# A change to a kernel

A Trainium2 kernel in raw Bass. Each change is traced through the code before it is run; then its result is given, and at the end why.

## The inputs

From the reference program:

~~~python
kernel_name = 'mk_pixart_seq_d2_seqx_r4_3214d6'
~~~

The reference program's inputs, by name, type and shape:

~~~text
x: float32 [32, 128, 256]
cond_1024: float32 [32, 256]
ctx_1024: float32 [32, 128, 256]
mask_BxS2_bf0: bool [32, 128]
L0_xcond_ada_w: float32 [256, 1536]
L0_xcond_ada_b: float32 [1536]
L0_xcond_qkv_w: float32 [256, 768]
L0_xcond_qkv_b: float32 [768]
L0_xcond_sa_proj_w: float32 [256, 256]
L0_xcond_sa_proj_b: float32 [256]
L0_xcond_q_w: float32 [256, 256]
L0_xcond_q_b: float32 [256]
L0_xcond_kv_w: float32 [256, 512]
L0_xcond_kv_b: float32 [512]
L0_xcond_ca_proj_w: float32 [256, 256]
L0_xcond_ca_proj_b: float32 [256]
L0_xcond_fc1_w: float32 [256, 1024]
L0_xcond_fc1_b: float32 [1024]
L0_xcond_fc2_w: float32 [1024, 256]
L0_xcond_fc2_b: float32 [256]
L1_xcond_ln1_w: float32 [512, 256]
L1_xcond_ln1_b: float32 [512]
L1_xcond_ln2_w: float32 [512, 256]
L1_xcond_ln2_b: float32 [512]
L1_xcond_ln3_w: float32 [512, 256]
L1_xcond_ln3_b: float32 [512]
L1_xcond_qkv_w: float32 [768, 256]
L1_xcond_sa_out_w: float32 [256, 256]
L1_xcond_q_w: float32 [256, 256]
L1_xcond_k_w: float32 [256, 256]
L1_xcond_v_w: float32 [256, 256]
L1_xcond_ca_out_w: float32 [256, 256]
L1_xcond_ffn_w1: float32 [1024, 256]
L1_xcond_ffn_b1: float32 [1024]
L1_xcond_ffn_w2: float32 [256, 1024]
L1_xcond_ffn_b2: float32 [256]
~~~

## The kernel

This version passes the check below. Parts that the changes do not touch are left out, as marked.

~~~python
import itertools
from contextlib import ExitStack
import numpy as np
import concourse.bass as bass
from concourse import mybir
F32 = mybir.dt.float32
F32R = mybir.dt.float32r
BF16 = mybir.dt.bfloat16
U8 = mybir.dt.uint8
U32 = mybir.dt.uint32
ALU = mybir.AluOpType
ACT = mybir.ActivationFunctionType
AX = mybir.AxisListType
P = 128
B, N, D, H = 32, 128, 256, 16
HD = D // H
DF = 4 * D
CT = D // P
FT = DF // P
GB = 4
NG = B // GB
GN = GB * N
# ... lines 23 to 31 left out
W_QKV = 0
W_Q = W_QKV + CT * 3 * D
W_KV = W_Q + CT * D
W_F1 = W_KV + CT * 2 * D
W_F2 = W_F1 + CT * DF
# ... lines 37 to 46 stand in the diff
ACT_UNIT, ACT_MOD = 0, 0
DVE_KEYS, DVE_SWAP, DVE_OUT = 1, 1, 0
POOL_ROTATE = 1
KEYS_LAG = 3
FIRST_STATS, FIRST_Z, FIRST_LNT = -12, -11, -10
# ... lines 52 to 54 left out
MOD_AT = (-13, -6, 19)
UNITS = [("k", SELF, 0), ("q", SELF, 0), ("k", SELF, 1), ("q", SELF, 1), ("v", SELF, 0), ("v", SELF, 1),
         ("k", CROSS, 0), ("v", CROSS, 0), ("k", CROSS, 1), ("q", CROSS, 0), ("v", CROSS, 1), ("q", CROSS, 1)]
ROPED = [unit for unit in UNITS if unit[0] != "v"]
UNIT_STEPS = ((-6, -5, -3, 2, 3, 4, 6, 7, 11, 14, 16, 18),
# ... lines 60 to 91 stand in the diff
STEPS = range(-PERIOD, (GROUPS - 1) * PERIOD + LAST + 1)
CHUNK_AT = {(NG - 1, 11): 0, (NG - 1, 29): 1, (NG, 11): 2, (NG, 29): 3}
SPLIT_AT = {(NG - 1, 14): 0, (NG, 3): 1, (NG, 18): 2, (NG + 1, 3): 3}
HEADS_OUT_AT = {(NG - 1, 17): SELF, (NG, 9): CROSS}
def batch_at(step, lag):
    for s, start in enumerate(START):
        b, r = divmod(step - start - lag, 2)
        if r == 0 and 0 <= b < GB:
# ... lines 100 to 102 left out
def closes(group, s):
    return s == SELF or group == GROUPS - 1
def score_at(group, step):
    for s, start in enumerate(START):
        for b, h in itertools.product(range(GB), range(2)):
            if step == start + max(2 * b + h, int(opens(group, s))):
                yield s, b, h
def turned_score_at(group, step):
    for s, start in enumerate(START):
        for b, h in itertools.product(range(GB), range(2)):
            if step == start + AT_EXP + min(2 * b + h, 2 * GB - 1 - int(closes(group, s))):
                yield s, b, h
def first_at(step, start):
    if 0 <= step - start < GB:
        yield step - start
def normed_at(step, lag, first):
    for s, b in batch_at(step, lag):
        yield s + 1, b
    for b in first_at(step, first):
        yield 0, b
# ... lines 123 to 136 stand in the diff
               if (step + d * PERIOD, place, d) < here]
    if not earlier:
        return None
    (_, _, d), stage, m = max(earlier)
    return d, stage, m
def build_blocks(nc, a, x_mid, gates_dram, out):
    ctx = ExitStack()
    with ctx:
        def sb(name, shape, dt=F32):
            return ctx.enter_context(nc.sbuf_tensor(name, shape, dt))
# ... lines 147 to 150 left out
        def chunk(c):
            return slice(CHUNKS[c], CHUNKS[c + 1])
# ... lines 153 to 164 left out
        bias_rows = sb("bias_rows", [P, 4, D])
        bias_v = sb("bias_v", [P, 2, CT])
        bias_cols = sb("bias_cols", [P, 8 + 2 * FT])
# ... lines 168 to 185 left out
        stats = sb("stats", [P, 3, GB, 6])
        mean_var = sb("mean_var", [P, 3, GB, 2])
        var_eps = sb("var_eps", [P, 3, GB])
        rstd = sb("rstd", [P, 3, GB])
        z = sb("z", [P, 4, D])
        ln3_w = sb("ln3_w", [P, CT, 2 * D])
        xt = sb("xt", [P, 3, CT, N])
        xt_hi = sb("xt_hi", [P, CT, GN], F32R)
        xt_lo = sb("xt_lo", [P, CT, GN], F32R)
        xm_hi = sb("xm_hi", [P, CT, GN], F32R)
        xm_lo = sb("xm_lo", [P, CT, GN], F32R)
        ctxt = sb("ctxt", [P, CT, GN])
        ctx_hi = sb("ctx_hi", [P, CT, GN], F32R)
        ctx_lo = sb("ctx_lo", [P, CT, GN], F32R)
        q_t = [sb(f"q_t{s}", [P, CT, GN]) for s in range(2)]
        k_t = [sb(f"k_t{s}", [P, CT, 2, GN]) for s in range(2)]
        v_pad = [sb(f"v_pad{s}", [P, GB, V_ROW]) for s in range(2)]
        neg_max = sb("neg_max", [P, 2, P])
        q_less = sb("q_less", [P, 2, CT, 2, N])
        probs_t = [sb(f"probs_t{n}", [P, ROWS, SLOTS, N]) for n in range(2)]
        mix_blocks = sb("mix_blocks", [P, SLOTS * N])
        rden = sb("rden", [P, H])
        head_blocks = sb("head_blocks", [P, D])
# ... lines 209 to 218 stand in the diff
            return late_gate if group == NG - 1 else side[:, 1]
        rotated = side[:].rearrange("p a b c -> p (a b c)").rearrange("p (a w n) -> p a w n", a=2, w=2)
        raw, rot = rotated[:, 0], rotated[:, 1]
        spare = [k_t[0][:].rearrange("p t e n -> p (t e n)"),
                 probs_t[0][:].rearrange("p r x n -> p (r x n)"),
                 probs_t[1][:].rearrange("p r x n -> p (r x n)"),
                 k_t[1][:].rearrange("p t e n -> p (t e n)")]
        stage = [spare[c][:, 0:CHUNKS[c + 1] - CHUNKS[c]] for c in range(4)]
# ... lines 227 to 230 left out
        gate_rows = delta_m[0:B].rearrange("p a c -> p (a c)")
        lnw = [w.rearrange("p b c -> p (b c)").rearrange("p (t n) -> p t n", t=CT) for w in (side[:, 1], x2)] + [ln3_w[:]]
        score = bank_pair("score")
        score_t = bank_pair("score_t")
        p_mix = bank("p_mix")
# ... lines 236 to 245 stand in the diff
            return score if closes(group, s) and b == GB - 1 and h == 1 else score_t
        p_mod = score[:, 0]
        p_gate = p_bias = p_mod_ff = p_mod_ln = p_out
        c_loaded = sem("c_loaded")
# ... lines 250 to 259 left out
        mod_step = sem("mod_step")
# ... lines 261 to 275 left out
        bias_added = sem("bias_added")
# ... lines 277 to 293 left out
        exps_made = sem("exps_made")
# ... lines 295 to 303 left out
        up_full = sem("up_full")
        gelu_made = sem("gelu_made")
        hid_hi_made = sem("hid_hi_made")
        hid_lo_made = sem("hid_lo_made")
        hid_used = sem("hid_used")
        out_moved = sem("out_moved")
# ... lines 310 to 314 left out
        x_loaded = [sem(f"x_loaded{b}") for b in range(GB)]
# ... lines 316 to 323 left out
        xt_hi_made = [sem(f"xt_hi_made{k}") for k in range(3)]
        xt_lo_made = [sem(f"xt_lo_made{k}") for k in range(3)]
# ... lines 326 to 331 left out
        def layer_of(group):
            return group // NG
        def around(group, *uses):
            return {d: uses[layer_of(group + d) % len(uses)] for d in (-1, 0, 1) if 0 <= group + d < GROUPS}
        def attended(eng, group, j):
            eng.wait_ge(x_updated if layer_of(group) == 0 else y_moved, group * 8 + j + 1)
        def unit_moved(eng, group, n):
            kind, s, half = UNITS[n]
# ... lines 340 to 342 left out
            elif layer_of(group) == 1:
                eng.wait_ge(raw_made, (group - NG) * len(ROPED) + ROPED.index(UNITS[n]) + 1)
# ... lines 345 to 352 left out
        def _(sp):
            ada_w = a["L0_xcond_ada_w"].rearrange("(t p) n -> t p n", p=P)
            sp.dma_start(cond[:], a["condT"].rearrange("(t p) b -> p t b", p=P)).then_inc(cond_loaded, 16)
            for b in range(GB):
                sp.dma_start(x_new[:, b, :], a["x"][b * N:(b + 1) * N, :]).then_inc(x_loaded[b], 16)
# ... lines 358 to 377 left out
            def load_x(group, b):
                src, row = (a["x"], group * GN) if layer_of(group) == 0 else (x_mid, (group - NG) * GN)
                if layer_of(group) == 1:
                    sp.wait_ge(stored, 16 * (GATE_STORES + group - NG + 1))
                sp.dma_start(x_new[:, b, :], src[row + b * N:row + (b + 1) * N, :]).then_inc(x_loaded[b], 16)
# ... lines 383 to 389 left out
            def store_x(group):
# ... lines 391 to 393 left out
                sp.dma_start(dst[row:row + GN, :].rearrange("(b p) c -> p b c", p=P), x2).then_inc(stored, 16)
            def body():
                for t in STEPS:
                    for group, step in live(t):
                        if step == (-PERIOD if group != NG + 1 else -10) and group:
                            sp.wait_ge(ctx_lo_made, group)
                            if group == NG + 1:
                                sp.wait_ge(gated_ff, NG * 4)
# ... lines 402 to 424 left out
                        if layer_of(group) == 0 and step == 24:
                            if group == NG - 1:
                                sp.wait_ge(ctx_lo_made, NG + 1)
# ... lines 428 to 435 left out
                        if (group, step) in HEADS_OUT_AT:
                            s = HEADS_OUT_AT[group, step]
                            sp.wait_ge(projected, NG * 8 - 4 if s == SELF else NG * 8)
# ... lines 439 to 444 left out
            load_weights(0, 2, stage, w_loaded)
# ... lines 446 to 448 left out
            sp.dma_start(bias_rows[:], a["bias_rows"].partition_broadcast(P)).then_inc(rows_loaded, 16)
            load_heads_out(0, SELF)
            load_heads_out(0, CROSS)
            load_weights(0, 3, stage, w_loaded)
# ... lines 453 to 456 left out
            sp.wait_ge(stored, 16 * (GATE_STORES + GROUPS))
        @block.tensor
        def _(pe):
            def product(dst, lhs, rhs, first, last, shared=False):
                pe.matmul(dst, lhs[1], rhs[0], start=first, stop=False, skip_group_check=shared)
                pe.matmul(dst, lhs[0], rhs[1], start=False, stop=False, skip_group_check=shared)
                return pe.matmul(dst, lhs[0], rhs[0], start=False, stop=last, skip_group_check=shared)
            def w(col, kt, stride, lo, width):
                c = col + kt * stride + lo
                return w_hi[:, c:c + width], w_lo[:, c:c + width]
# ... lines 467 to 472 stand in the diff
                    pe.wait_ge(mix_moved, (group + d) * 8 + m + 1)
                elif stage == "norm":
                    pe.wait_ge(ln_moved[m // GB], (group + d) * 4 + m % GB + 1)
                elif stage == "max":
                    pe.wait_ge(queries_less[1], (group + d) * 8 + m + 1)
                elif stage == "proj":
# ... lines 479 to 481 left out
            def turn_z(group, k, b):
                pe.wait_ge(z_made[k], group * 4 + b + 1)
                bank_free(group, "norm", 4 * k + b)
                for c in range(CT):
                    mm = pe.transpose(p_norm[:, c * P:(c + 1) * P], z[:, z_slot(k, b), c * P:(c + 1) * P], ident[:])
                mm.then_inc(z_turned[k], 1)
            def first_units(group, unit):
                kind, s, half = unit
                if group == 0 and unit == UNITS[0]:
                    pe.wait_ge(w_hi_made, 1)
                    pe.wait_ge(w_lo_dve, 1)
                elif group == 0 and (kind, s, half) == ("k", CROSS, 0):
# ... lines 494 to 501 left out
            def make_unit(group, n):
                kind, s, half = UNITS[n]
# ... lines 504 to 507 left out
                else:
                    pe.wait_ge(xt_hi_made[s], group * 4 + 2 * half + 2)
                    pe.wait_ge(xt_lo_made[s], group * 4 + 2 * half + 2)
                    hi, lo = xt_hi, xt_lo
                bank_free(group, "unit", n)
                col, stride, at = {("k", SELF): (W_QKV, 3 * D, D), ("q", SELF): (W_QKV, 3 * D, 0),
                                   ("v", SELF): (W_QKV, 3 * D, 2 * D), ("k", CROSS): (W_KV, 2 * D, 0),
                                   ("v", CROSS): (W_KV, 2 * D, D), ("q", CROSS): (W_Q, D, 0)}[kind, s]
                for part in range(2):
                    for c in range(CT):
                        if kind == "v":
                            cols = slice((2 * half + part) * N, (2 * half + part + 1) * N)
                            lhs, rhs = (hi[:, c, cols], lo[:, c, cols]), w(col, c, stride, at, D)
                        else:
                            cols = slice(half * HALF, (half + 1) * HALF)
                            lhs, rhs = w(col, c, stride, at + part * P, P), (hi[:, c, cols], lo[:, c, cols])
                        mm = product(p_unit[:, part * HALF:(part + 1) * HALF], lhs, rhs, c == 0, c == CT - 1)
                mm.then_inc(unit_full, 1)
            def rows(r):
                return slice(32 * r, 32 * r + 32)
            def scores(group, s, b, h):
                if b % 2 == 0 and h == 0:
                    half = b // 2
                    pe.wait_ge(keys_low, group * 4 + 2 * s + half + 1)
# ... lines 532 to 538 stand in the diff
                elif b == 0 and opens(group, s):
                    pe.wait_ge(exps_made, group * 16 + 2 * j)
                else:
                    pe.wait_ge(max_made, group * 16 + 2 * j + h - int(opens(group, s) and b == 1 and h == 0))
                masked = layer_of(group) == 0 and s == CROSS
                tokens = slice(b * N, (b + 1) * N)
                if masked:
                    if b == 0 and h == 0:
                        pe.wait_ge(mask_made, group + 1)
                    for r in (2 * h, 2 * h + 1):
                        mask = mask_row[rows(r), tokens].unsqueeze(1).broadcast_to([32, SLOTS, N])
                        pe.matmul(score_banks(group, s, b, h)[:, r % 2].rearrange("p (x n) -> p x n", x=SLOTS), ones_row[rows(r), :], mask,
                                  start=True, stop=False, skip_group_check=True)
                def products(t):
                    for r in (2 * h, 2 * h + 1):
                        mm = pe.matmul(score_banks(group, s, b, h)[:, r % 2, t * 2 * N:(t + 1) * 2 * N].rearrange("p (e n) -> p e n", e=2),
                                       q_t[s][rows(r), t, tokens], k_t[s][rows(r), t, :, tokens],
                                       start=not masked, stop=True, skip_group_check=masked)
                    if t == CT - 1:
                        mm.then_inc(scored, 1)
                return products
            def turned_scores(group, s, b, h):
                j = 4 * s + b
                pe.wait_ge(queries_less[0], group * 8 + j + 1)
                if not (opens(group, s) and b + h == 0) and not (closes(group, s) and b == GB - 1 and h == 1):
                    pe.wait_ge(exps_made, group * 16 + 2 * j + h)
                tokens = slice(b * N, (b + 1) * N)
                def products(part):
# ... lines 567 to 570 left out
                    for r in (2 * h, 2 * h + 1):
                        mm = pe.matmul(turned_banks(group, s, b, h)[:, r % 2, x * N:(x + 1) * N], k_t[s][rows(r), t, e, tokens],
                                       q_less[rows(r), j % 2, t, e, :], start=True, stop=True)
                    if part == SLOTS - 1:
                        mm.then_inc(scored_t, 1)
# ... lines 576 to 590 left out
            def turn_max(group, j):
                pe.wait_ge(max_made, group * 16 + 2 * j + 2)
                bank_free(group, "max", j)
                pe.transpose(p_max[:, 0:P], neg_max[:, j % 2, :], ident[:]).then_inc(max_turned, 1)
            def mix_values(group, s, b):
                j = 4 * s + b
                pe.wait_ge(exps_made, group * 16 + 2 * j + 2)
                pe.wait_ge(values_made, group * 4 + j // 2 + 1)
                bank_free(group, "mix", j)
                for x in range(SLOTS):
                    for r in range(ROWS):
                        at = VW * (4 * x + r)
                        mm = pe.matmul(mix_by_slot[rows(r), x // 2, x % 2], v_pad[s][:, b, at:at + 32],
                                       probs_t[j % 2][:, r, x, :].rearrange("p (q i) -> p q i", i=32),
                                       start=True, stop=True, tile_position=(0, 32 * r))
                mm.then_inc(mixed, 1)
            def project(group, s, b):
                j = 4 * s + b
                pe.wait_ge(heads_moved, group * 8 + j + 1)
                if group % NG == 0 and b == 0:
                    pe.wait_ge(w_out_loaded[s], 16 * (layer_of(group) + 1))
                bank_free(group, "proj", j)
# ... lines 613 to 656 stand in the diff
                    if t == GATES_AT:
                        gate_products()
                    elif t == MOD_FF_AT:
                        pe.wait_ge(gates_made, 1)
                        modulation((4, 3), p_mod_ff, 0)
                    elif t == MOD_LN_AT:
                        pe.wait_ge(bias_added, 1)
                        modulation_ln()
                    elif t == BIAS_AT:
# ... lines 666 to 676 left out
                    for group, step in live(t):
                        for kind, n in MLP_AT[layer_of(group)].get(step, ()):
                            if kind == "up":
# ... lines 680 to 692 left out
            def modulation(chunks, bank, at):
                for n, (chunk, o) in enumerate(itertools.product(chunks, range(CT))):
                    for c in range(CT):
                        mm = pe.matmul(bank[:, (at + n) * B:(at + n + 1) * B],
                                       ada[c][:, chunk * D + o * P:chunk * D + (o + 1) * P], silu[:, c, :],
                                       start=(c == 0), stop=(c == CT - 1))
                mm.then_inc(mod_full, 1)
            def gate_products():
                pe.wait_ge(ada_rest_loaded, 16 * CT)
                for g, chunk in enumerate((2, 5)):
                    for c in range(CT):
                        mm = pe.matmul(p_gate[0:B, g * D:(g + 1) * D], silu[:, c, :],
                                       ada[c][:, chunk * D:(chunk + 1) * D], start=(c == 0), stop=(c == CT - 1))
                mm.then_inc(mod_full, 1)
            def modulation_ln():
                pe.wait_ge(ln_loaded, 16 * 3)
                for n, (k, half, o) in enumerate(itertools.product(range(3), range(2), range(CT))):
                    for c in range(CT):
                        mm = pe.matmul(p_mod_ln[:, n * B:(n + 1) * B],
                                       lnw[k][:, c, half * D + o * P:half * D + (o + 1) * P], cond[:, c, :],
                                       start=(c == 0), stop=(c == CT - 1))
                mm.then_inc(mod_full, 1)
            def bias_products():
                pe.wait_ge(mod_step, 3)
                pe.wait_ge(bias_spread, 1)
                for s in range(2):
                    pe.wait_ge(w_out_loaded[s], 16)
                    for t in range(CT):
                        mm = pe.matmul(p_bias[:, s * D:(s + 1) * D], bias_v_wide[:, s, t, :], w_out[:, s, t, :],
                                       start=(t == 0), stop=(t == CT - 1))
                mm.then_inc(bias_turned, 1)
# ... lines 724 to 729 left out
        def _(act):
            def rows_used(group, k, half):
                if k == 1:
                    act.wait_ge(unit_full, group * len(UNITS) + UNITS.index(("v", SELF, half)) + 1)
# ... lines 734 to 740 stand in the diff
                    act.wait_ge(xt_lo_made[k], group * 4 + b)
                if b == 0:
                    act.wait_ge(mod_copied[k], group + 1)
                if b % 2 == 0:
                    rows_used(group, k, b // 2)
                for c in range(CT):
                    op = act.activation(xt[:, k, c, :], p_norm[:, c * P:(c + 1) * P], ACT.Identity,
                                        scale=mod_now[k][:, c, b:b + 1], bias=mod_now[k][:, 2 + c, b:b + 1])
                op.then_inc(ln_moved[k], 1)
                act.wait_ge(ln_moved[k], group * 4 + b + 1)
                dst = xm_hi if k == 2 else xt_hi
                act.copy(dst[:, :, b * N:(b + 1) * N], xt[:, k, :, :]).then_inc(xt_hi_made[k], 1)
            def move_unit(group, n):
                unit = UNITS[n]
                kind, s, half = unit
                m = 2 * s + half
                cols = slice(half * HALF, (half + 1) * HALF)
                if kind == "k" and half == 0:
                    if group == 0:
                        act.wait_ge(w_lo_dve, 1 if s == SELF else 3)
                    elif group == NG:
                        act.wait_ge(w_new_lo, 1 if s == SELF else 2)
                    elif group == NG + 1:
# ... lines 764 to 773 left out
                if kind == "v":
                    dst = v_pad[s][:, 2 * half:2 * half + 2, 0:H * VW].rearrange("p b (h w) -> p b h w", h=H)[:, :, :, 0:HD]
                    act.copy(dst, p_unit[:].rearrange("p (b h d) -> p b h d", b=2, h=H)).then_inc(values_made, 1)
                elif layer_of(group) == 1:
                    if m or not (group == NG):
                        if kind == "q":
                            act.wait_ge(queries_made, group * 4 + m)
                        else:
                            act.wait_ge(keys_summed, (group - NG) * 4 + m)
                    elif kind == "k":
                        act.wait_ge(gated_sa, NG * 4)
                        act.wait_ge(gated_ff, NG * 4 - 4)
                    act.activation(raw[:, int(kind == "q"), :], p_unit[:], ACT.Copy,
                                   scale=SCALE if kind == "q" else 1.0).then_inc(raw_made, 1)
                elif kind == "q":
                    for t in range(CT):
                        op = act.activation(q_t[s][:, t, cols], p_unit[:, t * HALF:(t + 1) * HALF],
                                            ACT.Identity, scale=SCALE, bias=bias_cols[:, 4 + 2 * s + t:5 + 2 * s + t])
                    op.then_inc(queries_made, 1)
                else:
                    for t in range(CT):
                        op = act.activation(k_t[s][:, t, 0, cols], p_unit[:, t * HALF:(t + 1) * HALF], ACT.Identity,
                                            scale=head_mask[:, 0:1], bias=key_bias[:, 0, 2 * s + t:2 * s + t + 1])
                    op.then_inc(keys_low, 1)
            def low_keys(group, unit):
                _, s, half = unit
                act.wait_ge(keys_summed, (group - NG) * 4 + 2 * s + half + 1)
                for t in range(CT):
# ... lines 802 to 817 stand in the diff
                act.wait_ge(scored_t, group * 16 + 2 * j + h + 1)
                if h == 0 and not (group == 0 and j < 2):
                    act.wait_ge(mixed, group * 8 + j - 1)
                if h == 0 and j < 2 and group == 0:
# ... lines 822 to 824 left out
                if layer_of(group) == 0 and s == CROSS:
                    op = act.activation(dst, src, ACT.Exp, bias=mask_now[:, b:b + 1])
                else:
                    op = act.activation(dst, src, ACT.Exp)
                op.then_inc(exps_made, 1)
# ... lines 830 to 834 left out
            def new_weights(at):
                c = SPLIT_AT[at]
                if c == 0:
                    act.wait_ge(unit_full, (NG - 1) * len(UNITS) + UNITS.index(("v", SELF, 1)) + 1)
# ... lines 839 to 847 stand in the diff
                for t in STEPS:
                    if t in FIRST_HI_AT:
                        split_weights(FIRST_HI_AT[t])
                    for group, step in live(t):
# ... lines 852 to 855 left out
                    for group, step in live(t):
                        for n in GELU_AT[layer_of(group)].get(step, ()):
                            gelu(group, n)
                    for group, step in live(t):
                        if layer_of(group) == 1 and step in KEYS_AT:
# ... lines 861 to 864 left out
                    for group, step in live(t):
                        if step == PRIME_GELU:
                            act.activation(primed[:], cond[:, 0, 0:1], ACT.Gelu)
                        elif step == PRIME_EXP[layer_of(group)]:
# ... lines 869 to 881 left out
            def split_weights(c):
                act.wait_ge(w_loaded[c], 16 * len(WEIGHTS[0][c]))
                act.copy(w_hi[:, chunk(c)], stage[c]).then_inc(w_hi_made, 1)
# ... lines 885 to 887 left out
        def _(dve):
# ... lines 889 to 898 left out
            def normalise(group, k, b):
# ... lines 900 to 903 left out
                dve.tensor_scalar(z[:, z_slot(k, b), :], src[:, b, :], mean_var[:, k, b, 0:1], rstd[:, k, b:b + 1],
                                  ALU.subtract, ALU.mult).then_inc(z_made[k], 1)
# ... lines 906 to 913 left out
            def swap(group, unit):
                kind, s, half = unit
# ... lines 916 to 919 left out
                dve.wait_ge(raw_made, (group - NG) * len(ROPED) + ROPED.index(unit) + 1)
                dve.sem_inc(dve_held, 1)
                dve.stream_shuffle(rot[:, which, :], raw[:, which, :], SWAP).then_inc(swapped, 1)
            def high_keys(group, unit):
                _, s, half = unit
                dve.wait_ge(keys_summed, (group - NG) * 4 + 2 * s + half + 1)
# ... lines 926 to 938 left out
            def less_max(group, s, b):
# ... lines 940 to 943 left out
                for e in range(2):
                    dve.scalar_tensor_tensor(q_less[:, j % 2, :, e, :],
                                             p_max[:, 0:N].unsqueeze(1).broadcast_to([P, CT, N]),
                                             head_mask[:, 1 - e:2 - e], q_t[s][:, :, b * N:(b + 1) * N],
                                             ALU.mult, ALU.add).then_inc(queries_less[e], 1)
            def turn_blocks(group, j):
# ... lines 950 to 952 left out
                dve.transpose(mix_blocks[:], p_mix[:]).then_inc(mix_moved, 1)
# ... lines 954 to 966 left out
            def take_output(group, j):
                b = j % 4
                dve.wait_ge(projected, group * 8 + j + 1)
                if layer_of(group) == 1:
                    dst, src = (x, x_new[:]) if j < 4 else (x2, x)
                    if group == NG and j == 0:
                        dve.wait_ge(x_updated, NG * 8)
                    if j == 4 and not (group == 0):
                        dve.wait_ge(stored, group * 16 + 16 * GATE_STORES)
                    dve.tensor_tensor(dst[:, b, :], p_proj[:, 0:D], src[:, b, :], ALU.add).then_inc(y_moved, 1)
                else:
                    if not (group == 0 and j < 2):
# ... lines 979 to 997 stand in the diff
                at = (0, 5, 9)[k]
                dve.tensor_copy(mod_now[k][:], mod[:, at:at + 4, bass.ds(group * GB, GB)]).then_inc(mod_copied[k], 1)
            def make_masks(group):
                dve.wait_ge(mask_loaded, group * 16 + 16)
                if not (group == 0):
                    dve.wait_ge(scored, group * 16)
                    dve.wait_ge(exps_made, group * 16)
                dve.tensor_scalar(mask_row[:], mask_u8[:], MASKED / 32, None, ALU.mult)
                dve.tensor_copy(mask_now[:], mask_all[:, bass.ds(group * GB, GB)]).then_inc(mask_made, 1)
            def new_low_weights(at):
                c = SPLIT_AT[at]
                dve.wait_ge(w_new_hi, c + 1)
                dve.tensor_tensor(w_lo[:, chunk(c)], new_stage[c], w_hi[:, chunk(c)].bitcast(F32), ALU.subtract)\
                   .then_inc(w_new_lo, 1)
            def body():
                for t in STEPS:
# ... lines 1014 to 1016 left out
                    elif t == GATES_AT:
                        dve.wait_ge(rows_loaded, 32)
                        dve.wait_ge(mod_full, 2)
                        dve.tensor_tensor(gate_rows, p_gate[0:B, :], gate_bias, ALU.add).then_inc(gates_made, 1)
                    elif t == MOD_FF_AT:
                        modulation(0, 2, 3, p_mod_ff[:, 0:4 * B], bias_mod[:, 4:8], 1)
                    elif t == BIAS_AT:
                        dve.wait_ge(bias_turned, 1)
                        dve.tensor_tensor(bias_rows[:, 0:2, :].rearrange("p s n -> p (s n)"),
                                          bias_rows[:, 0:2, :].rearrange("p s n -> p (s n)"), p_bias[:], ALU.add)\
                           .then_inc(bias_added, 1)
# ... lines 1028 to 1089 left out
            dve.tensor_scalar(silu_tmp[:], silu_tmp[:], 1.0, None, ALU.add).then_inc(silu_step, 1)
# ... lines 1091 to 1095 left out
            dve.tensor_scalar(bias_cols[:, 4:8], bias_cols[:, 4:8], SCALE, None, ALU.mult).then_inc(ready, 1)
            for e in range(2):
                for t in range(CT):
                    dve.tensor_scalar(key_bias[:, e].rearrange("p (s t) -> p t s", t=CT)[:, t],
                                      bias_cols[:, 0:4].rearrange("p (s t) -> p t s", t=CT)[:, t],
                                      head_mask[:, e:e + 1], one_row[:, e, t:t + 1], ALU.mult, ALU.add).then_inc(ready, 1)
            dve.tensor_scalar(mask_all[:], mask_cols_u8[:], MASKED, None, ALU.mult).then_inc(ready, 1)
            dve.tensor_copy(bias_v_wide, bias_v[:].unsqueeze(3).broadcast_to([P, 2, CT, P])).then_inc(bias_spread, 1)
            dve.wait_ge(ready, 16)
            def modulation(layer, k, full, src, bias, n):
                row = 0 if k == 0 else 1 + 4 * k
                dve.wait_ge(mod_full, full)
                dve.tensor_tensor(mod[:, row:row + 4, layer * B:(layer + 1) * B],
                                  src.rearrange("p (m b) -> p m b", m=4),
                                  bias.unsqueeze(2).broadcast_to([P, 4, B]), ALU.add).then_inc(mod_step, 1)
                dve.wait_ge(mod_step, 2 * n + 1)
                scales = mod[:, row:row + 2, layer * B:(layer + 1) * B]
                dve.tensor_scalar(scales, scales, 1.0, None, ALU.add).then_inc(mod_step, 1)
                dve.wait_ge(mod_step, 2 * n + 2)
# ... lines 1115 to 1120 left out
        def _(pool):
# ... lines 1122 to 1128 left out
            def split_xt(group, k, b):
                pool.wait_ge(xt_hi_made[k], group * 4 + b + 1)
                cols = slice(b * N, (b + 1) * N)
                hi, lo = (xm_hi, xm_lo) if k == 2 else (xt_hi, xt_lo)
                pool.tensor_tensor(lo[:, :, cols], xt[:, k], hi[:, :, cols].bitcast(F32), ALU.subtract)\
                    .then_inc(xt_lo_made[k], 1)
            def add_output(group, j):
# ... lines 1136 to 1150 left out
                pool.tensor_tensor(dst[:, b, :], src[:, b, :], delta[:, j % 2, :], ALU.add).then_inc(x_updated, 1)
            def add_hidden_output(group, b):
                pool.wait_ge(out_moved, group * 4 + b + 1)
# ... lines 1154 to 1159 left out
                pool.tensor_tensor(x2[:, b, :], x2[:, b, :], delta_m[:, b % 2, :], ALU.add).then_inc(x_done, 1)
            def rotate(group, unit):
                kind, s, half = unit
# ... lines 1163 to 1182 left out
                pool.tensor_tensor(dst, near, turned, ALU.add).then_inc(signal, 1)
            def split_ctx(group):
                pool.wait_ge(ctx_hi_made, group + 1)
                pool.tensor_tensor(ctx_lo[:], ctxt[:], ctx_hi[:].bitcast(F32), ALU.subtract).then_inc(ctx_lo_made, 1)
# ... lines 1187 to 1229 left out
    half = HD // 2
# ... lines 1231 to 1234 left out
def kernel(**inputs):
# ... lines 1236 to 1238 left out
    cols = lambda v: v.reshape(-1, P).T
# ... lines 1240 to 1294 left out
~~~

## The check

Each version is built for the chip and then run in the instruction-level simulator with its race detector on. The run must end, and the outputs must be finite and agree with the reference within bounds. A version can fail by a data race, a semaphore race, a deadlock, NaN or inf, wrong values, a read of memory that it has not written, or a refusal by the build. The simulator fills memory that was never written with NaN and refuses most reads of bytes that still belong to an earlier tile. The race detector takes semaphore waits and drains, with what follows from them, as order. Queue order serves between TensorE's matmuls and transposes, except in the row-tile case below; on another engine it does not order a compute instruction's write after an earlier compute instruction's read, whatever the distance. It also counts as data races, when nothing orders them, two engines on one PSUM bank and 32-partition quadrant, reads included; two matmuls from different row tiles of one tiling mode into one bank and quadrant; and two Pool instructions in which different Q7 cores both read or both write the same 16 partitions, the cores being counted from each operand's start partition. A wait on an engine's compute instruction covers its earlier compute instructions. Most reads of SBUF or PSUM bytes last written under another tensor's name are refused, padding included.

## Change 1, to the kernel above

~~~diff
--- before.py
+++ after.py
@@ -37,10 +37,9 @@
 W_ALL = W_F2 + FT * D
 CHUNKS = (W_QKV, W_Q, W_F1, W_F2, W_ALL)
 HALF = GN // 2
-HIDDEN = 2 * FT
-HID_SLOTS = 4
+HID_SLOTS, LOW_SLOTS, UP_BANKS = 3, 2, 2
 PERIOD = 26
-CROSS_FROM = 16
+CROSS_FROM = 18
 GROUPS = LAYERS * NG
 START = (0, CROSS_FROM)
 AT_TURN_MAX, AT_EXP, AT_MIX, AT_BLOCKS, AT_HEADS, AT_PROJ, AT_STATS, AT_Z, AT_LNT = 2, 3, 6, 7, 8, 9, 10, 11, 11
@@ -60,32 +59,35 @@
               (-6, -5, -3, 2, 3, 4, 6, 7, 12, 14, 16, 17))
 UNIT_AT = [dict(zip(steps, UNITS)) for steps in UNIT_STEPS]
 KEYS_AT = {step + KEYS_LAG: unit for step, unit in UNIT_AT[1].items() if unit[0] == "k"}
-def mlp_order(half):
+def mlp_order():
     u = [("up", f) for f in range(HID_SLOTS)]
     for f in range(FT):
         u.append(("down", f))
         if f + HID_SLOTS < FT:
             u.append(("up", f + HID_SLOTS))
-    return [(kind, FT * half + f) for kind, f in u]
+    return u
 MLP_FROM = PERIOD + 10
-MLP_COUNTS = ((2, 1, 2, 8, 2, 7, 7, 1, 0, 2), (2, 5, 2, 5, 7, 2, 5, 2, 1, 1))
+MLP_COUNTS = ((0, 1, 1, 3, 2, 3, 4, 2), (0, 1, 1, 3, 2, 3, 4, 2))
 MLP_AT, GELU_AT, OUT_AT, HIDDEN_AT = [[{} for _ in range(LAYERS)] for _ in range(4)]
 for _layer, _counts in enumerate(MLP_COUNTS):
-    _rest = mlp_order(0) + mlp_order(1)
+    _rest = mlp_order()
     for _step, _n in enumerate(_counts, MLP_FROM):
         MLP_AT[_layer][_step], _rest = _rest[:_n], _rest[_n:]
-        for _kind, _u in MLP_AT[_layer][_step]:
+        for _kind, _f in MLP_AT[_layer][_step]:
             if _kind == "up":
-                GELU_AT[_layer].setdefault(max(_step, MLP_FROM + 1), []).append(_u)
-                HIDDEN_AT[_layer].setdefault(max(_step, MLP_FROM + 1), []).append(("split", _u))
-            elif _u % FT == FT - 1:
-                OUT_AT[_layer][_step] = (0, 1) if _u < FT else (2, 3)
-                HIDDEN_AT[_layer].setdefault(_step, []).extend(("out", _b) for _b in OUT_AT[_layer][_step])
+                GELU_AT[_layer].setdefault(_step, []).append(_f)
+                if _f < LOW_SLOTS:
+                    HIDDEN_AT[_layer].setdefault(_step, []).append(("split", _f))
+            elif _f + LOW_SLOTS < FT:
+                HIDDEN_AT[_layer].setdefault(_step, []).append(("split", _f + LOW_SLOTS))
+            elif _f == FT - 1:
+                OUT_AT[_layer][_step] = range(GB)
+                HIDDEN_AT[_layer].setdefault(_step, []).extend(("out", _b) for _b in range(GB))
     assert not _rest
 PRIME_GELU = PERIOD + AT_EXP + 2 * GB - 2
 PRIME_EXP = [max(steps) for steps in GELU_AT]
 LAST = MLP_FROM + max(len(_counts) for _counts in MLP_COUNTS) + 1
-GATES_AT, MOD_FF_AT, BIAS_AT, MOD_LN_AT, MOD_ROWS_AT = 1, 2, 6, 10, 12
+GATES_AT, MOD_FF_AT, BIAS_AT, MOD_LN_AT, MOD_ROWS_AT = 1, 2, 4, 6, 8
 FIRST_HI_AT = {-4: 1, -2: 2, 5: 3}
 FIRST_LO_POOL_AT = {-2: 2}
 FIRST_LO_DVE_AT = {-8: 0, -4: 1, 6: 3}
@@ -123,14 +125,14 @@
 PE_ORDER = ("round", "proj", "max", "norm", "mlp", "first", "unit", "mix")
 PLACE = {stage: n for n, stage in enumerate(PE_ORDER)}
 BATCHES = [(s, b, START[s] + 2 * b) for s in range(2) for b in range(GB)]
-HOME = {"mix": "mix", "norm": "mix", "max": "max", "proj": "unit", "unit": "unit"}
+HOME = {'mix': 'mix', 'norm': 'mix', 'max': 'max', 'proj': 'out', 'unit': 'unit'}
 USES = [[(at + AT_MIX, PLACE["mix"], "mix", 4 * s + b) for s, b, at in BATCHES]
         + [(at + AT_TURN_MAX, PLACE["max"], "max", 4 * s + b) for s, b, at in BATCHES]
         + [(at + AT_LNT, PLACE["norm"], "norm", 4 * (s + 1) + b) for s, b, at in BATCHES]
         + [(FIRST_LNT + b, PLACE["first"], "norm", b) for b in range(GB)]
         + [(at + AT_PROJ, PLACE["proj"], "proj", 4 * s + b) for s, b, at in BATCHES]
         + [(step, PLACE["unit"], "unit", n) for n, step in enumerate(steps)] for steps in UNIT_STEPS]
-BANK_USES = {home: [sorted(use for use in uses if HOME[use[2]] == home) for uses in USES] for home in ("mix", "max", "unit")}
+BANK_USES = {home: [sorted(use for use in uses if HOME[use[2]] == home) for uses in USES] for home in ("mix", "max", "unit", "out")}
 def use_before(banks, stage, n):
     here = [(step, place, 0) for step, place, st, m in banks[0] if (st, m) == (stage, n)][0]
     earlier = [((step + d * PERIOD, place, d), st, m) for d, bank in banks.items() for step, place, st, m in bank
@@ -209,10 +211,10 @@
         heads_t = sb("heads_t", [P, CT, N])
         delta = sb("delta", [P, 2, D])
         delta_m = sb("delta_m", [P, 2, D])
-        hid = sb("hid", [P, 2, HALF])
-        hid_hi = sb("hid_hi", [P, HID_SLOTS, HALF], F32R)
-        hid_lo = sb("hid_lo", [P, HID_SLOTS, HALF], F32R)
-        bias_v_wide = hid[:].rearrange("p a n -> p (a n)").rearrange("p (s t n) -> p s t n", s=2, t=CT)
+        hid = sb("hid", [P, LOW_SLOTS, GN])
+        hid_hi = sb("hid_hi", [P, HID_SLOTS, GN], F32R)
+        hid_lo = sb("hid_lo", [P, LOW_SLOTS, GN], F32R)
+        bias_v_wide = hid[:, 0].rearrange("p (s t n) -> p s t n", s=2, t=CT)
         gate_sa = side[:, 0]
         late_gate = ctxt[:].rearrange("p t n -> p (t n)").rearrange("p (b c) -> p b c", b=GB)
         def gate_ff(group):
@@ -236,10 +238,10 @@
         p_max = bank("p_max")
         p_unit = bank("p_unit")
         p_out = bank("p_out")
-        home = {"mix": p_mix, "max": p_max, "unit": p_unit}
+        home = {"mix": p_mix, "max": p_max, "unit": p_unit, "out": p_out}
         p_norm, p_proj = home[HOME["norm"]], home[HOME["proj"]]
         mix_by_slot = p_mix[:].rearrange("p (c q e i) -> p c e q i", c=CT, q=N // 32, e=2)
-        up_ring = [score_t[:, 0], score_t[:, 1], score[:, 0], score[:, 1]]
+        p_up, p_down = score, score_t
         def score_banks(group, s, b, h):
             return score_t if opens(group, s) and b == 0 and h == 1 else score
         def turned_banks(group, s, b, h):
@@ -467,6 +469,9 @@
             def bank_free(group, stage, n):
                 before = use_before(around(group, *BANK_USES[HOME[stage]]), stage, n)
                 if before is None:
+                    if stage == "proj":
+                        pe.wait_ge(mod_step, 10)
+                        pe.wait_ge(bias_added, 1)
                     return
                 d, stage, m = before
                 if stage == "mix":
@@ -532,7 +537,8 @@
                     pe.wait_ge(keys_high, group * 4 + 2 * s + half + 1)
                     pe.wait_ge(queries_made, group * 4 + 2 * s + half + 1)
                     if b == 0 and s == CROSS and group:
-                        pe.wait_ge(gelu_made, group * HIDDEN)
+                        pe.wait_ge(gelu_made, group * FT)
+                        pe.wait_ge(out_moved, group * GB)
                 j = 4 * s + b
                 if group == 0 and j == 0:
                     pe.wait_ge(mod_step, 1)
@@ -613,44 +619,37 @@
                 for t in range(CT):
                     mm = pe.matmul(p_proj[:, 0:D], heads_t[:, t, :], w_out[:, s, t, :], start=(t == 0), stop=(t == CT - 1))
                 mm.then_inc(projected, 1)
-            def up(group, u):
-                half, f = divmod(u, FT)
-                if u == 0 and group == 0:
+            def up(group, f):
+                if f == 0 and group == 0:
                     pe.wait_ge(w_hi_made, 3)
                     pe.wait_ge(w_lo_pool, 1)
-                elif u == 0 and group == NG:
+                elif f == 0 and group == NG:
                     pe.wait_ge(w_new_hi, 3)
                     pe.wait_ge(w_new_lo, 3)
-                if u < HID_SLOTS:
-                    pe.wait_ge(exps_made, (group + 1) * 16 + (8 if group < GROUPS - 1 else 0) - (1 if u < 2 else 0))
-                else:
-                    pe.wait_ge(gelu_made, group * HIDDEN + u - HID_SLOTS + 1)
                 if f == 0:
-                    pe.wait_ge(xt_hi_made[2], group * 4 + 2 * half + 2)
-                    pe.wait_ge(xt_lo_made[2], group * 4 + 2 * half + 2)
-                cols = slice(half * HALF, (half + 1) * HALF)
+                    pe.wait_ge(exps_made, (group + 1) * 16 + (8 if group < GROUPS - 1 else 0))
+                    pe.wait_ge(xt_hi_made[2], group * 4 + 4)
+                    pe.wait_ge(xt_lo_made[2], group * 4 + 4)
+                elif f >= UP_BANKS:
+                    pe.wait_ge(gelu_made, group * FT + f - UP_BANKS + 1)
                 for c in range(CT):
-                    mm = product(up_ring[u % 4][:, 0:HALF], w(W_F1, c, DF, f * P, P),
-                                 (xm_hi[:, c, cols], xm_lo[:, c, cols]), c == 0, c == CT - 1)
+                    mm = product(p_up[:, f % UP_BANKS], w(W_F1, c, DF, f * P, P), (xm_hi[:, c, :], xm_lo[:, c, :]),
+                                 c == 0, c == CT - 1)
                 mm.then_inc(up_full, 1)
-            def down(group, u):
-                half, f = divmod(u, FT)
-                if u == 0 and group == 0:
+            def down(group, f):
+                if f == 0 and group == 0:
                     pe.wait_ge(w_hi_made, 4)
                     pe.wait_ge(w_lo_dve, 3)
-                    pe.wait_ge(mod_step, 10)
-                elif u == 0 and group == NG:
+                elif f == 0 and group == NG:
                     pe.wait_ge(w_new_hi, 4)
                     pe.wait_ge(w_new_lo, 4)
-                pe.wait_ge(hid_hi_made, group * HIDDEN + u + 1)
-                pe.wait_ge(hid_lo_made, group * HIDDEN + u + 1)
-                if f == 0 and half:
-                    pe.wait_ge(out_moved, group * 4 + 2)
-                slot = u % HID_SLOTS
-                for k in range(2):
-                    mm = product(p_out[:, k * D:(k + 1) * D],
-                                 (hid_hi[:, slot, k * N:(k + 1) * N], hid_lo[:, slot, k * N:(k + 1) * N]),
-                                 w(W_F2, f, D, 0, D), f == 0 and k == 0, f == FT - 1, shared=True)
+                pe.wait_ge(hid_hi_made, group * FT + f + 1)
+                pe.wait_ge(hid_lo_made, group * FT + f + 1)
+                slot = f % HID_SLOTS
+                for b in range(GB):
+                    tokens = slice(b * N, (b + 1) * N)
+                    mm = product(p_down[:, b // 2, b % 2 * D:(b % 2 + 1) * D], (hid_hi[:, slot, tokens], hid_lo[:, f % LOW_SLOTS, tokens]),
+                                 w(W_F2, f, D, 0, D), f == 0 and b % 2 == 0, f == FT - 1, shared=True)
                 mm.then_inc(hid_used, 1)
             def body():
                 for t in STEPS:
@@ -734,7 +733,7 @@
                 elif group and k == 0:
                     act.wait_ge(unit_full, (group - 1) * len(UNITS) + UNITS.index(("q", CROSS, half)) + 1)
                 elif group:
-                    act.wait_ge(up_full, (group - 1) * HIDDEN + FT * (half + 1))
+                    act.wait_ge(up_full, group * FT)
             def modulate(group, k, b):
                 act.wait_ge(z_turned[k], group * 4 + b + 1)
                 if b:
@@ -802,16 +801,16 @@
                     op = act.activation(k_t[s][:, t, 0, half * HALF:(half + 1) * HALF], rot[:, 0, t * HALF:(t + 1) * HALF],
                                         ACT.Identity, scale=head_mask[:, 0:1], bias=one_row[:, 0, t:t + 1])
                 op.then_inc(keys_low, 1)
-            def gelu(group, u):
-                act.wait_ge(up_full, group * HIDDEN + u + 1)
-                if u >= 2:
-                    act.wait_ge(hid_lo_made, group * HIDDEN + u - 1)
-                if u >= HID_SLOTS:
-                    act.wait_ge(hid_used, group * HIDDEN + u - HID_SLOTS + 1)
-                m = 8 + FT * layer_of(group) + u % FT
-                act.activation(hid_hi[:, u % HID_SLOTS, :], up_ring[u % 4][:, 0:HALF], ACT.Gelu, bias=bias_cols[:, m:m + 1])\
+            def gelu(group, f):
+                act.wait_ge(up_full, group * FT + f + 1)
+                if f >= LOW_SLOTS:
+                    act.wait_ge(hid_lo_made, group * FT + f - LOW_SLOTS + 1)
+                if f >= HID_SLOTS:
+                    act.wait_ge(hid_used, group * FT + f - HID_SLOTS + 1)
+                m = 8 + FT * layer_of(group) + f
+                act.activation(hid_hi[:, f % HID_SLOTS, :], p_up[:, f % UP_BANKS], ACT.Gelu, bias=bias_cols[:, m:m + 1])\
                    .then_inc(hid_hi_made, 1)
-                act.activation(hid[:, u % 2, :], up_ring[u % 4][:, 0:HALF], ACT.Gelu, bias=bias_cols[:, m:m + 1])\
+                act.activation(hid[:, f % LOW_SLOTS, :], p_up[:, f % UP_BANKS], ACT.Gelu, bias=bias_cols[:, m:m + 1])\
                    .then_inc(gelu_made, 1)
             def exps(group, s, b, h):
                 j = 4 * s + b
@@ -839,9 +838,9 @@
                 elif c == 1:
                     act.wait_ge(unit_full, NG * len(UNITS))
                 elif c == 2:
-                    act.wait_ge(up_full, NG * HIDDEN)
+                    act.wait_ge(up_full, NG * FT)
                 else:
-                    act.wait_ge(hid_used, NG * HIDDEN)
+                    act.wait_ge(hid_used, NG * FT)
                 act.wait_ge(w_new[c], 16 * len(WEIGHTS[1][c]))
                 act.copy(w_hi[:, chunk(c)], new_stage[c]).then_inc(w_new_hi, 1)
             def body():
@@ -979,19 +978,19 @@
                         dve.wait_ge(x_updated, group * 8 + j - 1)
                     dve.tensor_tensor(delta[:, j % 2, :], p_proj[:, 0:D], bias_rows[:, j // 4, :], ALU.add)\
                        .then_inc(y_moved, 1)
-            def split_hidden(group, u):
-                dve.wait_ge(gelu_made, group * HIDDEN + u + 1)
-                if u >= HID_SLOTS:
-                    dve.wait_ge(hid_used, group * HIDDEN + u - HID_SLOTS + 1)
-                dve.wait_ge(hid_hi_made, group * HIDDEN + u + 1)
-                dve.tensor_tensor(hid_lo[:, u % HID_SLOTS, :], hid[:, u % 2, :],
-                                  hid_hi[:, u % HID_SLOTS, :].bitcast(F32), ALU.subtract).then_inc(hid_lo_made, 1)
+            def split_hidden(group, f):
+                dve.wait_ge(gelu_made, group * FT + f + 1)
+                if f >= LOW_SLOTS:
+                    dve.wait_ge(hid_used, group * FT + f - LOW_SLOTS + 1)
+                dve.wait_ge(hid_hi_made, group * FT + f + 1)
+                dve.tensor_tensor(hid_lo[:, f % LOW_SLOTS, :], hid[:, f % LOW_SLOTS, :],
+                                  hid_hi[:, f % HID_SLOTS, :].bitcast(F32), ALU.subtract).then_inc(hid_lo_made, 1)
             def take_hidden_output(group, b):
-                dve.wait_ge(hid_used, group * HIDDEN + FT * (b // 2 + 1))
+                dve.wait_ge(hid_used, group * FT + FT)
                 if b >= 2:
                     dve.wait_ge(x_done, group * 4 + b - 1)
-                dve.tensor_tensor(delta_m[:, b % 2, :], p_out[:, b % 2 * D:(b % 2 + 1) * D], bias_rows[:, 2 + layer_of(group), :],
-                                  ALU.add).then_inc(out_moved, 1)
+                dve.tensor_tensor(delta_m[:, b % 2, :], p_down[:, b // 2, b % 2 * D:(b % 2 + 1) * D],
+                                  bias_rows[:, 2 + layer_of(group), :], ALU.add).then_inc(out_moved, 1)
             def copy_mod(group, k):
                 if not (group == 0):
                     dve.wait_ge(ln_moved[k], group * 4)
~~~

### Trace

1. Hunks in order.
   - Constants: `HIDDEN` goes, `HID_SLOTS, LOW_SLOTS, UP_BANKS = 3, 2, 2`, and `CROSS_FROM` 16→18.
   - MLP schedule: 8 whole-group units (FT = 8) replace 16 half units; the mod and bias steps move to 1, 2, 4, 6, 8.
   - Banks: "proj" moves from p_unit to p_out, "up" takes the `score` pair, "down" takes the `score_t` pair.
   - SBUF: `hid`, `hid_hi`, `hid_lo` become GN wide, and `bias_v_wide` becomes `hid[:, 0]`.
   - `bank_free` gains a first-proj wait, and CROSS scores gain an `out_moved` wait.
   - `up`, `down`, `gelu`, `split_hidden`, `take_hidden_output`, `rows_used` and `new_weights` count in FT.

2. Schedule. `mlp_order()` gives u0 u1 u2 d0 u3 d1 u4 d2 u5 d3 u6 d4 u7 d5 d6 d7, 16 entries. The counts sum to 0+1+1+3+2+3+4+2 = 16, so `assert not _rest` holds.
   - PE: step 37 u0; 38 u1; 39 u2 d0 u3; 40 d1 u4; 41 d2 u5 d3; 42 u6 d4 u7 d5; 43 d6 d7.
   - Gelus fall at 37:[0], 38:[1], 39:[2,3], 40:[4], 41:[5], 42:[6,7].
   - Splits fall at 37:0, 38:1, 39:2, 40:3, 41:4,5, 42:6,7, and the four outs at 43.

3. Can the ring deadlock?
   - First trips: u2 needs `gelu_made` 1 (step 37), d0 needs `hid_lo_made` 1 (37), u3 needs `gelu_made` 2 (38).
   - gelu 3 needs `hid_lo_made` 2 and `hid_used` 1, which is d0, issued before u3.
   - Middle: split 4 needs gelu 4 and `hid_used` 3 (d2, step 41). d4 at 42 needs split 4. u7 needs `gelu_made` 6 (gelu 5, step 41).
   - Last: d5 needs split 5 (step 41). gelu 7 needs `hid_lo_made` 6 and `hid_used` 5. Split 7 needs `hid_used` 6 (d5). d7 needs split 7 (42).
   - Every MLP wait on TensorE points to an earlier step, so there is no cycle among these.

4. Are the rings overwritten early?
   - `hid_hi` slot f%3: gelu f waits for d(f-3), and for split f-2, which covers split f-3.
   - `hid` slot f%2: the wait `hid_lo_made >= f-1` is split f-2, its last reader.
   - `hid_lo` slot f%2: split f waits `hid_used >= f-1`, which is d(f-2).
   - At a new group's f = 0 no ring wait is present, but `up_full` of u0 follows the old group's d7 on the tensor queue. The skill's TensorE page says matmuls start and complete in program order, and d7 had waited for the last split. Closed.

5. PSUM of "up".
   - Bank f%2 is rewritten for f≥2 only after `gelu_made >= f-1`, counted from the second activation, so both reads of that bank are over.
   - u0 waits `exps_made` (group+1)*16+8, all SELF exps of the next group, or all 16·GROUPS at the end. Those exps end at step 9 of group+1 (closing pair moved up by one), one step before the MLP window opens. The exps cover both `score` and `score_t`; max reads precede them through `less_max`.

6. PSUM of "down". Token block b goes to bank b//2, columns 256·(b%2).
   - Start is set only for f = 0 with b even. The Trainium skill's PSUM page says the first flag clears the whole bank's bits over the written quadrants, so b odd, without start, overwrites at first and then accumulates. No other group opens in these banks meanwhile.
   - The CROSS scores at step 19 of group+1 (b = 0, h = 0 and h = 1) come next, h = 1 in these banks and h = 0 in `score`. `gelu_made >= group*FT` and `out_moved >= group*GB` stand before both.

7. The proj bank. p_out also holds p_gate, p_mod_ff, p_bias and p_mod_ln.
   - The first proj (group 0, j = 0, step 9) finds `before is None` and waits `mod_step` 10 and `bias_added` 1. The old `down` required the same `mod_step` count, so 10 is reachable. Reads of p_gate and p_bias are earlier on VectorE.
   - PE order is gates 1, ff 2, bias 4, LN 6; the rows are due at 8, before proj at 9. `bias_products` waits `mod_step` 3 and LN waits `bias_added`.
   - `take_output` reading `bias_rows` is now ordered after their update through this wait. The later-proj wait is in omitted lines.

8. `bias_v_wide` is 2·2·128 = 512 columns, exactly `hid[:, 0]`. It is written in the prologue, and its PE readers at step 4 precede u0, whose `up_full` gates the first gelu. Closed by that wait.

9. `CROSS_FROM = 18`. CROSS scores run 19..25 and next SELF scores begin at 26, continuing the two-step cadence.
   - SELF h0 of group+1 waits `max_made` at a running count, and turned scores wait on the running `exps_made`. exps j = 0 at step 29 waits for mix of the previous j = 6 at 28.
   - CROSS norms end at 35, before u0 at 37, which waits `xt_lo_made[2]` group*4+4. p_mix order is derived by `use_before`: norms at 29..35 odd, mixes even.

10. The four outs now share one step: does out 2's `x_done >= group*4+1` block? Pool's `add_hidden_output(0)` needs `out_moved` 1 and whatever Pool has queued ahead.
    - At group+1's step 17 that would include split_xt of the SELF norm b = 3, fed by VectorE's `normalise` in the same step, if Pool's body put it ahead.
    - In the old schedule, an up at step 39 sat behind the norm of step 13 on TensorE while its split sat in the same VectorE step. That works only with `normalise` ahead of the hidden work. No proj, rotation or swap falls on step 17. The loop bodies themselves are omitted.

11. `rows_used` for k = 2 waits `up_full >= group*FT`, all reads of xm by earlier groups. `new_weights` c = 2 at NG step 18 follows u7 at NG step 16; c = 3 at NG+1 step 3 follows d7. SP's `gated_ff` NG*4 is now met after NG step 17, where the old counts gave step 19.

12. SBUF: the old trio takes 2048+4096+4096 = 10240 B per partition, the new one 4096+6144+4096 = 14336, so +4096. Many allocations are omitted, so the total cannot be formed; a refusal for space stays possible.

13. Operands: "up" moves 512 columns into one 2 KiB bank; ACT and DVE reads stay inside one bank, with one PSUM input each.

14. Weighing. No printed line gives a fault. The riskiest new access is "down" writing `score_t`, closed by the `exps_made` wait in `up` before it and `out_moved` in `scores` after it. Residual doubt lies in the unseen loop bodies and the 4 KiB growth. A pass is forecast.

Verdict before the run: it passes the check (chance of passing: 75 in 100).

### Result

The version passed the check.

## Why change 1 passed

A near version deadlocked:

~~~text
DeadlockException: Deadlock detected!
simulate(): machine quiescent with 5 timeline(s) still parked — deadlock:
  Core 0: PE waits for DVE, DVE waits for PE.
  Core 0: PE is stuck at I-1732 (EventSemaphore, just before kernel.py:556): out_moved (Sem161) is 0 and must be >= 4. DVE I-18364 (TensorTensor, kernel.py:992) would add 1, but comes 3 instructions after I-18359, where DVE is stuck; 63 more instructions would add to it.
  Core 0: DVE is stuck at I-18359 (EventSemaphore, just before kernel.py:935): scored (Sem140) is 24 and must be >= 25. PE I-1743 (Matmult, kernel.py:560) would add 1, but comes 10 instructions after I-1732, where PE is stuck; 231 more instructions would add to it.
[cut]
~~~

From that version to this one:

~~~diff
--- before.py
+++ after.py
@@ -40,5 +40,5 @@
 HID_SLOTS, LOW_SLOTS, UP_BANKS = 3, 2, 2
 PERIOD = 26
-CROSS_FROM = 16
+CROSS_FROM = 18
 GROUPS = LAYERS * NG
 START = (0, CROSS_FROM)
~~~

The place most easily broken is the wait that now guards the reuse of p_down's banks: `pe.wait_ge(out_moved, group * GB)` before group g+1's first CROSS scores. It is met only after group g's d7. `MLP_COUNTS` puts d6, d7 and all four outs at step 36+7 = 43, which is step 17 of group g+1. With `CROSS_FROM = 18` the first CROSS score comes at step 18 or 19 (`opens` is left out), so TensorE has issued d7 first.

The near version differs only in `CROSS_FROM = 16`. There the score comes at step 16 or 17, and `PE_ORDER` lists "round" (likely the scores) before "mlp". TensorE would then meet the wait ahead of d7; the message does not show d7 and closes the cycle through VectorE's queue. The message fits group 1: `out_moved` is 0 and must be 4. VectorE is stuck 3 instructions short of the first addition, needing `scored` 25 at 24: 16 for group 0 plus 8 SELF scores, so the next is the first CROSS score, which stands behind TensorE's wait.

The rule is in-order waiting on each queue, taken from the code and the message: a wait must not precede, on its own queue, work its increment needs.

On a chip. No chip run of this version is shown, and a pass in the simulator leaves that open.

The trace in hindsight. Step 6 came nearest: it placed the CROSS scores at step 19 behind `out_moved`, while step 2 put the outs at 43, which is 17. Yet step 6 tested that wait for bank reuse only, and step 9 did not test `CROSS_FROM = 18` against it. Whether it could come ahead of d7 on TensorE, or the outs stand behind a wait for those scores on VectorE, was never asked, although 19 > 17 answers it; the margin of `CROSS_FROM` went unnamed. Step 3 limited its cycle test to MLP waits.

Step 6's 19 rests on the left-out `opens`; step 10 rests on left-out loop bodies, and the later-proj wait in step 7 is unprinted. The result settles step 12's doubt about 4096 B more per partition, and step 10's doubt about the loop bodies, for this check.

To carry over. When a change moves a reader of PSUM into banks that the next group's scores reuse, compare the step of that reader with the step of the new guarding wait, and check that the matmuls the reader needs come earlier on TensorE's own queue than that wait, and that the reader comes earlier on its own queue than any wait for those scores.
